# Reordering the ACT and PE work inside the attention/router pipeline step, with the rank matmuls moved into a later step

A Trainium2 kernel in raw Bass, reviewed for correctness before it was run.

## The reference

~~~python
import numpy as np
import jax
import jax.numpy as jnp
def _softmax(x, axis=-1):
    return jax.nn.softmax(x, axis=axis)
def _gelu(x):
    return jax.nn.gelu(x, approximate=True)
def _silu(x):
    return jax.nn.silu(x)
def _sigmoid(x):
    return jax.nn.sigmoid(x)
def _layernorm(x, axis=-1, eps=1e-05):
    m = jnp.mean(x, axis=axis, keepdims=True)
    v = jnp.var(x, axis=axis, keepdims=True)
    return (x - m) / jnp.sqrt(v + eps)
def _scatter_add(tgt, idx, src, axis=0):
    return tgt.at[idx].add(src)
def _segment_sum(src, seg, n):
    return jax.ops.segment_sum(src, seg, n)
kernel_name = 'mk_flamingo_gated_d1_seqx_r8_f89d4c'
def setup_inputs(seed: int=0):
    np.random.seed(seed)
    _w = jnp.asarray
    def _rec_inputs():
        import jax
        import jax.numpy as jnp
        _rk = jax.random.key(seed)
        x = 7.22e-05 + 1 * jax.random.normal(jax.random.fold_in(_rk, 1), (8, 256, 128), jnp.float32)
        _lenS = 256 - jax.random.randint(jax.random.fold_in(_rk, 7), (8,), 0, max(1, 256 // 4) + 1, jnp.int32)
        _lenS2 = 64 - jax.random.randint(jax.random.fold_in(_rk, 8), (8,), 0, max(1, 64 // 4) + 1, jnp.int32)
        _ctx_768P = jax.random.normal(jax.random.fold_in(_rk, 11), (8, 16, 96), jnp.float32)
        _ctx_768c = jax.random.dirichlet(jax.random.fold_in(_rk, 511), 0.3 * jnp.ones((16,), jnp.float32), (8, 64))
        _ctx_768t = jnp.einsum('bsk,bkd->bsd', _ctx_768c, _ctx_768P)
        _ctx_768t = _ctx_768t * jax.lax.rsqrt(jnp.mean(jnp.square(_ctx_768t)) + 1e-12) * 0.953939
        ctx_768 = -0.000191848 + 0.999787 * (_ctx_768t + 0.3 * jax.random.normal(jax.random.fold_in(_rk, 611), (8, 64, 96), jnp.float32))
        _validS = jnp.arange(256)[None, :] < _lenS[:, None]
        _validS2 = jnp.arange(64)[None, :] < _lenS2[:, None]
        _causal = jnp.tril(jnp.ones((256, 256), dtype=bool))
        mask_BxS2_bk0 = jnp.logical_not(jnp.broadcast_to(_validS2[:, :], (8, 64)))
        _g = jax.random.normal(jax.random.fold_in(_rk, 9001), (2, 1), jnp.float32)
        _g = jnp.sign(_g) * jnp.maximum(jnp.abs(_g), 1.0) + (_g == 0) * 1.0
        g_xattn = _g[0]
        g_ffn = _g[1]
        return (x, ctx_768, mask_BxS2_bk0, g_xattn, g_ffn)
    x, ctx_768, mask_BxS2_bk0, g_xattn, g_ffn = _rec_inputs()
    def _L0_xattn_setup():
        import jax, jax.numpy as jnp
        import numpy as np
        HEADS = 8
        DIM_HEAD = 64
        QUERY_DIM = 128
        CONTEXT_DIM = 96
        INNER = HEADS * DIM_HEAD
        key = jax.random.key(seed)
        ks = jax.random.split(key, 8)
        b, n, j = (4, 256, 256)
        x = jax.random.normal(ks[0], (b, n, QUERY_DIM), dtype=jnp.float32)
        context = jax.random.normal(ks[1], (b, j, CONTEXT_DIM), dtype=jnp.float32)
        mask = jax.random.randint(ks[2], (b, j), 0, 2).astype(jnp.bool_)
        W_q = jax.random.normal(ks[3], (QUERY_DIM, INNER), dtype=jnp.float32) / np.sqrt(QUERY_DIM)
        W_k = jax.random.normal(ks[4], (CONTEXT_DIM, INNER), dtype=jnp.float32) / np.sqrt(CONTEXT_DIM)
        W_v = jax.random.normal(ks[5], (CONTEXT_DIM, INNER), dtype=jnp.float32) / np.sqrt(CONTEXT_DIM)
        W_o = jax.random.normal(ks[6], (INNER, QUERY_DIM), dtype=jnp.float32) / np.sqrt(INNER)
        b_o = jax.random.normal(ks[7], (QUERY_DIM,), dtype=jnp.float32) * 0.01
        return {'x': x, 'context': context, 'mask': mask, 'W_q': W_q, 'W_k': W_k, 'W_v': W_v, 'W_o': W_o, 'b_o': b_o}
    _L0_xattn_all = _L0_xattn_setup()
    _L0_xattn_in = {k: v for k, v in _L0_xattn_all.items() if k in ('W_q', 'W_k', 'W_v', 'W_o', 'b_o')}
    del _L0_xattn_all
    def _L0_ffn_setup():
        import jax, jax.numpy as jnp
        import numpy as np
        D = 128
        E = 12
        HS = 2 * D
        HR = 3 * D
        TAU = 1.5
        def _geglu(h):
            a, g = jnp.split(h, 2, axis=-1)
            return a * jax.nn.gelu(g, approximate=False)
        key = jax.random.key(seed)
        ks = jax.random.split(key, 12)
        def xavier(k, shape):
            fan_in, fan_out = (shape[-2], shape[-1])
            lim = jnp.sqrt(6.0 / (fan_in + fan_out))
            return jax.random.uniform(k, shape, jnp.float32, -lim, lim)
        x = jax.random.normal(ks[0], (2, 128, D), jnp.float32)
        Ws1 = xavier(ks[1], (D, 2 * HS))
        bs1 = jnp.zeros((2 * HS,), jnp.float32)
        Ws2 = xavier(ks[2], (HS, D))
        bs2 = jnp.zeros((D,), jnp.float32)
        We1 = xavier(ks[3], (E, D, 2 * HR))
        be1 = jnp.zeros((E, 2 * HR), jnp.float32)
        We2 = xavier(ks[4], (E, HR, D))
        be2 = jnp.zeros((E, D), jnp.float32)
        Wr = xavier(ks[5], (D, E))
        br = jnp.zeros((E,), jnp.float32)
        return {'x': x, 'Ws1': Ws1, 'bs1': bs1, 'Ws2': Ws2, 'bs2': bs2, 'We1': We1, 'be1': be1, 'We2': We2, 'be2': be2, 'Wr': Wr, 'br': br}
    _L0_ffn_all = _L0_ffn_setup()
    _L0_ffn_in = {k: v for k, v in _L0_ffn_all.items() if k in ('Ws1', 'bs1', 'Ws2', 'bs2', 'We1', 'be1', 'We2', 'be2', 'Wr', 'br')}
    del _L0_ffn_all
    return {'x': x, 'ctx_768': ctx_768, 'mask_BxS2_bk0': mask_BxS2_bk0, 'g_xattn': g_xattn, 'g_ffn': g_ffn, 'L0_xattn_W_q': _L0_xattn_in['W_q'], 'L0_xattn_W_k': _L0_xattn_in['W_k'], 'L0_xattn_W_v': _L0_xattn_in['W_v'], 'L0_xattn_W_o': _L0_xattn_in['W_o'], 'L0_xattn_b_o': _L0_xattn_in['b_o'], 'L0_ffn_Ws1': _L0_ffn_in['Ws1'], 'L0_ffn_bs1': _L0_ffn_in['bs1'], 'L0_ffn_Ws2': _L0_ffn_in['Ws2'], 'L0_ffn_bs2': _L0_ffn_in['bs2'], 'L0_ffn_We1': _L0_ffn_in['We1'], 'L0_ffn_be1': _L0_ffn_in['be1'], 'L0_ffn_We2': _L0_ffn_in['We2'], 'L0_ffn_be2': _L0_ffn_in['be2'], 'L0_ffn_Wr': _L0_ffn_in['Wr'], 'L0_ffn_br': _L0_ffn_in['br']}
def reference(x, ctx_768, mask_BxS2_bk0, g_xattn, g_ffn, L0_xattn_W_q, L0_xattn_W_k, L0_xattn_W_v, L0_xattn_W_o, L0_xattn_b_o, L0_ffn_Ws1, L0_ffn_bs1, L0_ffn_Ws2, L0_ffn_bs2, L0_ffn_We1, L0_ffn_be1, L0_ffn_We2, L0_ffn_be2, L0_ffn_Wr, L0_ffn_br):
    import jax
    import jax.numpy as jnp
    def _L0_xattn_ref(x, context, mask, W_q, W_k, W_v, W_o, b_o):
        import jax, jax.numpy as jnp
        import numpy as np
        HEADS = 8
        DIM_HEAD = 64
        QUERY_DIM = 128
        CONTEXT_DIM = 96
        INNER = HEADS * DIM_HEAD
        b, n, _ = x.shape
        j = context.shape[1]
        scale = DIM_HEAD ** (-0.5)
        q = (x @ W_q).reshape(b, n, HEADS, DIM_HEAD)
        k = (context @ W_k).reshape(b, j, HEADS, DIM_HEAD)
        v = (context @ W_v).reshape(b, j, HEADS, DIM_HEAD)
        sim = jnp.einsum('bihd,bjhd->bhij', q, k) * scale
        max_neg = -jnp.finfo(sim.dtype).max
        sim = jnp.where(mask[:, None, None, :], sim, max_neg)
        attn = jax.nn.softmax(sim, axis=-1)
        out = jnp.einsum('bhij,bjhd->bihd', attn, v).reshape(b, n, INNER)
        return out @ W_o + b_o
    def _L0_ffn_ref(x, Ws1, bs1, Ws2, bs2, We1, be1, We2, be2, Wr, br):
        import jax, jax.numpy as jnp
        import numpy as np
        D = 128
        E = 12
        HS = 2 * D
        HR = 3 * D
        TAU = 1.5
        def _geglu(h):
            a, g = jnp.split(h, 2, axis=-1)
            return a * jax.nn.gelu(g, approximate=False)
        B, T, Dm = x.shape
        xf = x.reshape(-1, Dm)
        ys = _geglu(xf @ Ws1 + bs1) @ Ws2 + bs2
        logits = (xf @ Wr + br) / TAU
        top_val, top_idx = jax.lax.top_k(logits, 2)
        top_w = jax.nn.softmax(top_val, axis=-1)
        onehot = jax.nn.one_hot(top_idx, E, dtype=x.dtype)
        w = jnp.einsum('nke,nk->ne', onehot, top_w)
        h = jnp.einsum('nd,edh->enh', xf, We1) + be1[:, None, :]
        act = _geglu(h)
        yE = jnp.einsum('enh,ehd->end', act, We2) + be2[:, None, :]
        yr = jnp.einsum('end,ne->nd', yE, w)
        return (ys + yr).reshape(B, T, Dm)
    x = x + jnp.tanh(g_xattn[0]) * _L0_xattn_ref(_layernorm(x, axis=-1), ctx_768, mask_BxS2_bk0, L0_xattn_W_q, L0_xattn_W_k, L0_xattn_W_v, L0_xattn_W_o, L0_xattn_b_o)
    x = x + jnp.tanh(g_ffn[0]) * _L0_ffn_ref(_layernorm(x, axis=-1), L0_ffn_Ws1, L0_ffn_bs1, L0_ffn_Ws2, L0_ffn_bs2, L0_ffn_We1, L0_ffn_be1, L0_ffn_We2, L0_ffn_be2, L0_ffn_Wr, L0_ffn_br)
    return x
_drawn_inputs = setup_inputs
def setup_inputs(seed=0):
    import zlib
    import numpy as np
    out = dict(_drawn_inputs(seed))
    spreads = {'L0_ffn_bs1': (0.0, 0.1),
     'L0_ffn_bs2': (0.0, 0.1),
     'L0_ffn_be1': (0.0, 0.1),
     'L0_ffn_be2': (0.0, 0.1),
     'L0_ffn_br': (0.0, 0.1)}
    factors = {'L0_xattn_b_o': 4.868}
    for name, (base, spread) in spreads.items():
        noise = np.random.default_rng([zlib.crc32(name.encode()), seed]).standard_normal(out[name].shape)
        drawn = base * np.exp(spread * noise) if base else spread * noise
        out[name] = jnp.asarray(drawn.astype(out[name].dtype))
    for name, factor in factors.items():
        out[name] = (out[name] * factor).astype(out[name].dtype)
    return out
~~~

## The kernel before

This version passed the check below.

Parts that the change does not touch are left out, as marked.

~~~python
from contextlib import ExitStack
import concourse.bass as bass
from concourse import mybir
F32 = mybir.dt.float32
BF16 = mybir.dt.bfloat16
I32 = mybir.dt.int32
U32 = mybir.dt.uint32
U8 = mybir.dt.uint8
ALU = mybir.AluOpType
ACT = mybir.ActivationFunctionType
AX = mybir.AxisListType
P = 128
HEADS = 8
DH = 64
TAU = 1.5
EPS = 1e-5
MASKED = -float(2 ** 120)
NOWHERE = 1 << 20
def flamingo_block(nc, x, ctx, mask, g_xattn, g_ffn, Wq, Wk, Wv, Wo, bo,
                   Ws1, bs1, Ws2, bs2, We1, be1, We2, be2, Wr, br, out):
    B, T, D = x.shape
    KEYS, C = ctx.shape[1:]
    E, _, HE = We1.shape
    HS = Ws1.shape[1]
    HR, HSH = HE // 2, HS // 2
    RC = HR // P
    SC = HSH // P
    TOKENS = B * T
    J = T // P
    NT = B * J
    CAP = TOKENS + P
    ROW = D + 2
    TILES = (2 * TOKENS + E * (P - 1)) // P
    assert D == P and T % P == 0 and HEADS * DH == Wq.shape[1] and HEADS * KEYS == 512
    assert J == 2 and SC == 2 and TILES % 4 == 3 and B % 2 == 0
    slots = nc.dram_tensor("slots", [E * CAP + P, ROW], F32).ap()
    bias_dram = nc.dram_tensor("bias_dram", [E, 3, HE + D], BF16).ap()
    chosen = nc.dram_tensor("chosen", [2 * TOKENS, D], F32).ap()
    with ExitStack() as stack:
        def sb(name, shape, dt=F32):
            return stack.enter_context(nc.sbuf_tensor(name, shape, dt))
        def sem(name):
            return stack.enter_context(nc.semaphore(name))
        bank = [stack.enter_context(nc.psum_tensor(f"bank{i}", [P, 512], F32)) for i in range(8)]
# ... lines 45 to 66 left out
        b_parts = sb("b_parts", [E, 3, HE + D], BF16)
        ident = sb("ident", [P, P])
        before = sb("before", [P, P], BF16)
        ones_b = sb("ones_b", [P, P], BF16)
        one_row = sb("one_row", [P, P], BF16)
        three_rows = sb("three_rows", [P, P], BF16)
# ... lines 73 to 88 left out
        xnT = sb("xnT", [P, 2, J * P])
        x2T = sb("x2T", [P, B, J * P])
        x2T_now = sb("x2T_now", [P, 2, J * P])
        ln2r = sb("ln2r", [P, J])
        smax = sb("smax", [P, 2, J, HEADS])
# ... lines 94 to 113 left out
        rs2 = sb("rs2", [P, 2, J])
        payload = sb("payload", [P, 2, J, 2, ROW])
        lg = sb("lg", [P, J, E])
        top = sb("top", [P, J, 8])
# ... lines 118 to 123 left out
        oh = sb("oh", [P, J, 2, E])
        hot = sb("hot", [P, 2, J, E], BF16)
        seen = sb("seen", [P, B + 1, E], BF16)
        seen_j = sb("seen_j", [P, E], BF16)
        pb = sb("pb", [P, J, E])
# ... lines 129 to 166 left out
        xnT_pe xnT_done scores_pe smax_done shifted_done exp_done ssum_done srec_done norm_done
        prT_pe prT_done pv_pe x1_done st2_done mv2_done ln2_done y2_done q2a q2b q2c q2d gz2_done rs2_done x2T_kept pay_x pay_meta
        res0_done x2T_pe x2T_done logits_pe lg_done top_done topi_done topf_done gd_done ge_done
        gz_done gr_done oh_done hot_done seenj_done seen_done pos_pe pb_done sl_done slotf_done slot_done
        cnt_pe cnt_done chain chain_dve apart_dve apart_pool pad_ready table_done pads_stored
        up_pe gel_done hidS_done yS_pe yS_done
        tokT_pe tokT_done meta_done hid_done hidT_pe hidT_done y_pe yt_done
        fin_a fin_done stored""".split()
        S = {n: sem(n) for n in names}
# ... lines 176 to 189 left out
        def tile_steps(eng, body):
# ... lines 191 to 195 left out
            for i in range(TILES - 1, TILES + 2):
                body(i, i % 4)
        def since(eng, s, first, semaphore, count):
            if not isinstance(s, int) or s >= first:
                eng.wait_ge(semaphore, count)
        def apart(eng, *waits):
            for semaphore, count in waits:
                eng.wait_ge(semaphore, count)
            eng.sem_inc(S["apart_dve" if eng is nc.vector else "apart_pool"], 1)
        def pick(t, b):
            if isinstance(b, int):
                return t[:, b]
# ... lines 208 to 212 left out
        def _(sp):
# ... lines 214 to 251 left out
            def load(k, u):
                since(sp, k, 4, S["tokT_pe"], k - 3)
                since(sp, k, 4, S["meta_done"], k - 3)
                r = sp.value_load(row_i[0:1, bass.ds(k, 1)], min_val=0, max_val=E * CAP)
                sp.dma_start(tok[:, u, :], slots[bass.ds(r, P), :]).then_inc(tile_in[u], 16)
# ... lines 257 to 277 left out
        def _(pool):
            g = nc.gpsimd
            g.memset(ident[:, :], 0.0)
            g.memset(before[:, :], 1.0)
            g.memset(pad_row[:, :], 0.0)
            g.memset(one_row[:, :], 0.0)
            g.memset(three_rows[:, :], 0.0)
            g.memset(ones_b[:, :], 1.0)
            g.memset(eps_c[:, :], EPS)
            g.memset(seen[:, 0, :], 0.0)
            g.memset(tri_e[:, :, :], 1.0)
            g.iota(iota_e[:, :], [[1, E]], base=0, channel_multiplier=0, allow_small_or_imprecise_dtypes=True)
            g.iota(base_e[:, :], [[CAP, E]], base=0, channel_multiplier=0, allow_small_or_imprecise_dtypes=True)
            g.iota(tile_no[:, :], [[1, TILES]], base=0, channel_multiplier=0, allow_small_or_imprecise_dtypes=True)
            g.iota(dest_i[:, :, :, :], [[2 * T, B], [2, J], [1, 2]], base=0, channel_multiplier=2 * J
                   ).then_inc(S["chain"], 1)
            pool.wait_ge(S["chain"], 1)
            g.affine_select(out=ident[:, :], in_=ident[:, :], compare_op=ALU.not_equal, fill=1.0, base=0,
                            pattern=[[-1, P]], channel_multiplier=1)
            g.affine_select(out=before[:, :], in_=before[:, :], compare_op=ALU.is_gt, fill=0.0, base=0,
                            pattern=[[1, P]], channel_multiplier=-1)
            g.affine_select(out=tri_e[:, :, :], in_=tri_e[:, :, :], compare_op=ALU.is_ge, fill=0.0, base=0,
# ... lines 300 to 317 left out
            def step(s, par):
                if on(s, 0):
                    for j in range(J):
                        pool.wait_ge(S["srec_done"], s * J + (j + 1))
                        since(pool, s, 1, S["prT_pe"], s * J + (j - 1))
                        g.tensor_tensor(pr[:, j, :].rearrange("p (h k) -> p h k", h=HEADS),
                                        ex[:, j, :].rearrange("p (h k) -> p h k", h=HEADS),
                                        srec[:, par, j, :].unsqueeze(2).to_broadcast([P, HEADS, KEYS]),
                                        ALU.mult).then_inc(S["norm_done"], 1)
                if on(s, 1):
                    b = s - 1
                    q = 1 - par
                    pool.wait_ge(S["x1_done"], s)
                    g.tensor_tensor(pick(res, b), x1[:, q, :, :], bs2_sb[:, :].unsqueeze(1).to_broadcast([P, J, D]),
                                    ALU.add).then_inc(S["res0_done"], 1)
                    if not isinstance(s, int) or s >= 3:
                        apart(pool, (scat[q], (s - (1 + q)) * (16 * J)))
                    g.tensor_copy(payload[:, q, :, :, D + 1:D + 2].rearrange("p j k o -> p j (k o)").bitcast(I32),
                                  pick(dest_i, b)).then_inc(S["pay_meta"], 1)
                if on(s, 2):
                    b = s - 2
                    apart(pool, (S["slot_done"], s - 1), (S["pay_x"], (s - 1) * J), (S["gr_done"], (s - 1) * 2),
                          (S["pay_meta"], s - 1))
                    for j in range(J):
                        for k in range(2):
                            g.indirect_dma_start(
                                out=slots[:, :],
                                out_offset=bass.IndirectOffsetOnAxis(ap=slot_i[:, par, j, k:k + 1], axis=0),
                                in_=payload[:, par, j, k, :], in_offset=None).then_inc(scat[par], 16)
            steps(pool, step)
            def tile(i, u):
# ... lines 349 to 353 left out
                if on(i, 2, TILES):
                    v = (u - 2) % 4
                    apart(pool, (S["yt_done"], i - 1), (S["meta_done"], i - 1))
                    g.indirect_dma_start(
                        out=chosen[:, :],
                        out_offset=bass.IndirectOffsetOnAxis(ap=meta[:, v, 1:2].bitcast(U32), axis=0),
                        in_=yt[:, v, :], in_offset=None, bounds_check=2 * TOKENS - 1, oob_is_err=False
                    ).then_inc(tile_out[v], 16)
            tile_steps(pool, tile)
        @block.scalar
        def _(act):
            a = nc.scalar
            act.wait_ge(S["ld_small"], 80)
            a.activation(tg[:, :], gates[:, :], ACT.Tanh).then_inc(S["tg_done"], 1)
            act.wait_ge(S["mv1_done"], NT + J)
            act.wait_ge(S["consts"], 1)
            a.activation(sd1[:, :, :], mv1[:, :, :, 1], ACT.Sqrt, bias=eps_c[:, 0:1]).then_inc(S["sd1_done"], 1)
            act.wait_ge(S["setup_pe"], 2)
            a.activation(wkT, bank[1][:, 0:4 * C].rearrange("p (c n) -> p c n", c=4), ACT.Copy
                         ).then_inc(S["setup_act"], 1)
            act.wait_ge(S["setup_pe"], 4)
            a.activation(wvT, bank[3][:, 0:4 * C].rearrange("p (c n) -> p c n", c=4), ACT.Copy
                         ).then_inc(S["setup_act"], 1)
            act.wait_ge(S["setup_pe"], 6)
            a.activation(a_sb[:, 1, :, :], bank[5][0:C, :].rearrange("p (c n) -> p c n", c=4), ACT.Copy
                         ).then_inc(S["setup_act"], 1)
            act.wait_ge(S["setup_pe"], 8)
            a.activation(bvo_sb[:, 1, :, :], bank[7][0:C, :].rearrange("p (c n) -> p c n", c=4), ACT.Copy
                         ).then_inc(S["setup_act"], 1)
            for h in range(1, HEADS, 2):
                act.wait_ge(S["fold_pe"], h + 1)
                a.activation(m_sb[:, :, h, :], bank[h % 4][:, :].rearrange("p (b k) -> p b k", b=B), ACT.Copy
                             ).then_inc(S["fold_evac"], 1)
            for n in range(1, 8, 2):
                act.wait_ge(S["fold_pe"], HEADS + n + 1)
                for half in range(2):
                    ins = a.activation(vw_sb[64:128, n // 2 * 2 + half, :, :],
                                       bank[4 + n % 4][64 * half:64 * half + 64, :].rearrange("p (c n) -> p c n", c=4),
                                       ACT.Copy)
                ins.then_inc(S["fold_evac"], 1)
            def normalise(b, par):
                since(act, b, 2, S["xnT_pe"], b - 1)
                for j in range(J):
                    a.activation(xn[:, par, j, :], pick(x_sb, b)[:, j, :], ACT.Identity,
                                 bias=pick(nb1, b)[:, j:j + 1], scale=pick(rs1, b)[:, j:j + 1]
                                 ).then_inc(S["xn_done"], 1)
            def keep_xnT(b, par):
                act.wait_ge(S["xnT_pe"], b + 1)
                since(act, b, 2, S["scores_pe"], (b - 1) * J)
                a.activation(xnT[:, par, :], bank[4][:, 0:J * P], ACT.Copy).then_inc(S["xnT_done"], 1)
            def exponent(s, j):
                act.wait_ge(S["shifted_done"], s * J + (j + 1))
                since(act, s, 1, S["norm_done"], s * J + (j - 1))
                a.activation(ex[:, j, :], shifted[:, j, :], ACT.Exp, scale=DH ** -0.5).then_inc(S["exp_done"], 1)
            def keep_prT(s, j):
                act.wait_ge(S["prT_pe"], (s - 1) * J + (j + 1))
                since(act, s, 2, S["pv_pe"], (s - 1) * J + (j - 1))
                a.activation(prT[:, j, :, :], bank[2 + j][:, :].rearrange("p (c n) -> p c n", c=4), ACT.Copy
                             ).then_inc(S["prT_done"], 1)
            def step(s, par):
                if on(s, 1):
                    keep_prT(s, 0)
                if on(s, 0):
                    exponent(s, 0)
                if on(s, 1):
                    keep_prT(s, 1)
                if on(s, 2):
                    act.wait_ge(S["x2T_pe"], s - 1)
                    a.activation(x2T_now[:, par, :], bank[5][:, 0:J * P], ACT.Copy).then_inc(S["x2T_done"], 1)
                if on(s, 0):
                    exponent(s, 1)
                if on(s, 2):
                    a.activation(pick(x2T, s - 2), bank[5][:, 0:J * P], ACT.Copy).then_inc(S["x2T_kept"], 1)
                if on(s, 0):
                    normalise(s + 1, 1 - par)
                if on(s, 2):
                    act.wait_ge(S["gd_done"], s - 1)
                    a.activation(ge[:, :], gd[:, :], ACT.Exp, scale=1.0 / TAU).then_inc(S["ge_done"], 1)
                if on(s, 0):
                    keep_xnT(s + 1, 1 - par)
                if on(s, 1):
                    q = 1 - par
                    act.wait_ge(S["mv2_done"], s * J)
                    a.activation(ln2[:, :], mv2[:, :, 1], ACT.Ln, bias=eps_c[:, 0:1]).then_inc(S["ln2_done"], 1)
                    act.wait_ge(S["ln2_done"], s)
                    a.activation(y2[:, :], ln2[:, :], ACT.Exp, scale=-0.5).then_inc(S["y2_done"], 1)
                    act.wait_ge(S["rs2_done"], s)
                    since(act, s, 3, scat[q], (s - (1 + q)) * (16 * J))
                    for j in range(J):
                        a.activation(payload[:, q, j, :, 0:D], x1[:, q, j, :].unsqueeze(1).to_broadcast([P, 2, D]),
                                     ACT.Identity, bias=nb2[:, j:j + 1], scale=ln2r[:, j:j + 1]
                                     ).then_inc(S["pay_x"], 1)
            act.wait_ge(S["rs1_done"], 1)
            normalise(0, 0)
            keep_xnT(0, 0)
            a.add_instruction(mybir.InstLoadActFuncSet(name=nc.get_next_instruction_name(), act_func_set_id=6, ins=[], outs=[]))
            steps(act, step)
            for c in range(4):
                for m in range(SC):
                    n = SC * c + m
                    act.wait_ge(S["up_pe"], n + 1)
                    if n >= 2:
                        act.wait_ge(S["hidS_done"], n - 1)
                    a.activation(gel[:, m, :], bank[m][:, :], ACT.Gelu, bias=bs1_sb[:, SC + m:SC + m + 1]
                                 ).then_inc(S["gel_done"], 1)
            U0 = 4 * SC
            def tile(i, u):
                par = u % 2
                if on(i, 0, TILES):
                    act.wait_ge(S["up_pe"], i + (U0 + 1))
                    if isinstance(i, int) and i < 2:
                        act.wait_ge(S["hidS_done"], U0)
                    else:
                        act.wait_ge(S["hid_done"], i - 1)
                    a.activation(gel[:, par, 0:HR], bank[par][:, 0:HR], ACT.Gelu).then_inc(S["gel_done"], 1)
                if on(i, 2, TILES):
                    v = (u - 2) % 4
                    act.wait_ge(S["y_pe"], i - 1)
                    act.wait_ge(S["meta_done"], i - 1)
                    since(act, i, 6, tile_out[v], (i - (2 + v)) * 4)
                    a.activation(yt[:, v, :], bank[4][:, 0:D], ACT.Copy, scale=meta[:, v, 0:1]
                                 ).then_inc(S["yt_done"], 1)
            tile_steps(act, tile)
        @block.vector
        def _(dve):
            v = nc.vector
            v.memset(x_sb[:, B, :, :], 0.0).then_inc(S["x_spare"], 1)
            dve.wait_ge(S["ld_x"], 16)
            dve.wait_ge(S["x_spare"], 1)
            for t in range(NT + J):
                v.bn_stats(st1[:, t, :], x_sb[:, t // J, t % J, :]).then_inc(S["st1_done"], 1)
            dve.wait_ge(S["st1_done"], NT + J)
            for t in range(NT + J):
                v.bn_aggr(mv1[:, t // J, t % J, :], st1[:, t, :]).then_inc(S["mv1_done"], 1)
            dve.wait_ge(S["setup_pe"], 1)
# ... lines 489 to 530 left out
            def step(s, par):
# ... lines 532 to 534 left out
                if now:
# ... lines 536 to 539 left out
                    for j in range(J):
                        dve.wait_ge(S["smax_done"], s * J + (j + 1))
                        since(dve, s, 1, S["exp_done"], s * J + (j - 1))
                        v.tensor_tensor(shifted[:, j, :].rearrange("p (h k) -> p h k", h=HEADS), sc[j],
                                        smax[:, par, j, :].unsqueeze(2).to_broadcast([P, HEADS, KEYS]), ALU.subtract
# ... lines 545 to 552 left out
                if two:
                    dve.wait_ge(S["logits_pe"], n)
                    v.tensor_tensor(lg[:, :, :], bank[7][:, 0:J * E].rearrange("p (j e) -> p j e", j=J),
                                    br_sb[:, :].unsqueeze(1).to_broadcast([P, J, E]), ALU.add).then_inc(S["lg_done"], 1)
                if now:
                    sum_exp(0)
                if two:
                    apart(dve, (S["lg_done"], n))
                    for j in range(J):
                        v.max(top[:, j, :], lg[:, j, :]).then_inc(S["top_done"], 1)
# ... lines 563 to 582 left out
                if one:
                    dve.wait_ge(S["pv_pe"], s * J)
                    since(dve, s, 3, S["res0_done"], s - 2)
                    if isinstance(s, int) and s == 1:
                        dve.wait_ge(S["xb_done"], B)
                    v.scalar_tensor_tensor(out=x1[:, q, :, :].rearrange("p j d -> p (j d)"), in0=bank[6][:, 0:J * D],
                                           scalar=tg[:, 0:1], in1=pick(xb, s - 1).rearrange("p j d -> p (j d)"),
                                           op0=ALU.mult, op1=ALU.add).then_inc(S["x1_done"], 1)
                if two:
                    dve.wait_ge(S["oh_done"], n)
                    v.tensor_tensor(hot[:, par, :, :], oh[:, :, 0, :], oh[:, :, 1, :], ALU.add).then_inc(S["hot_done"], 1)
                if one:
                    dve.wait_ge(S["x1_done"], s)
                    v.bn_stats(st2[:, 0, :], x1[:, q, 0, :]).then_inc(S["st2_done"], 1)
                if two:
                    dve.wait_ge(S["hot_done"], n)
                    v.tensor_tensor(seen_j[:, :], pick(seen, s - 2), hot[:, par, 0, :], ALU.add
                                    ).then_inc(S["seenj_done"], 1)
                if one:
                    v.bn_stats(st2[:, 1, :], x1[:, q, 1, :]).then_inc(S["st2_done"], 1)
                if two:
                    dve.wait_ge(S["seenj_done"], n)
                    v.tensor_tensor(pick(seen, s - 1), seen_j[:, :], hot[:, par, 1, :], ALU.add
                                    ).then_inc(S["seen_done"], 1)
                if one:
# ... lines 608 to 610 left out
                if two:
                    dve.wait_ge(S["ge_done"], n)
                    v.tensor_scalar(gz[:, :], ge[:, :], 1.0, None, ALU.add).then_inc(S["gz_done"], 1)
                    dve.wait_ge(S["pos_pe"], n)
                    v.tensor_tensor(pb[:, :, :], bank[7][:, 32:32 + J * E].rearrange("p (j e) -> p j e", j=J),
                                    base_e[:, :].unsqueeze(1).to_broadcast([P, J, E]), ALU.add).then_inc(S["pb_done"], 1)
# ... lines 617 to 621 left out
                    dve.wait_ge(S["gz2_done"], n)
                    since(dve, s, 4, scat[par], (s - (2 + par)) * (16 * J))
                    v.tensor_scalar(payload[:, par, :, 0, D:D + 1].rearrange("p j o -> p (j o)"), gr[:, :], tg[:, 1:2],
                                    None, ALU.mult).then_inc(S["gr_done"], 1)
                    v.scalar_tensor_tensor(out=payload[:, par, :, 1, D:D + 1].rearrange("p j o -> p (j o)"),
                                           in0=gr[:, :], scalar=tg[:, 1:2], in1=ge[:, :], op0=ALU.mult,
                                           op1=ALU.mult).then_inc(S["gr_done"], 1)
# ... lines 629 to 641 left out
                if one:
                    dve.wait_ge(S["q2b"], s)
                    v.tensor_scalar(rs2[:, 1, :], rs2[:, 0, :], -0.5, 1.5, ALU.mult, ALU.add).then_inc(S["q2c"], 1)
                    dve.wait_ge(S["q2c"], s)
                    since(dve, s, 2, S["pay_x"], (s - 1) * J)
                    v.tensor_tensor(ln2r[:, :], y2[:, :], rs2[:, 1, :], ALU.mult).then_inc(S["q2d"], 1)
                    dve.wait_ge(S["q2d"], s)
# ... lines 649 to 695 left out
            def tile(i, u):
# ... lines 697 to 699 left out
                if on(i, 1, TILES):
                    dve.wait_ge(S["hidT_pe"], i)
                    since(dve, i, 3, S["y_pe"], i - 2)
                    v.tensor_copy(hidT[:, 1 - par, :], bank[6 - par][:, 0:HR]).then_inc(S["hidT_done"], 1)
                if on(i, 0, TILES):
                    dve.wait_ge(S["gel_done"], i + (U0 + 1))
                    since(dve, i, 2, S["hidT_pe"], i - 1)
                    v.tensor_tensor(hid[:, par, :], bank[2 + par][:, 0:HR], gel[:, par, 0:HR], ALU.mult
                                    ).then_inc(S["hid_done"], 1)
# ... lines 709 to 718 left out
        def _(pe):
# ... lines 720 to 722 left out
            for c in range(4):
                ins = t.transpose(bank[0][:, c * P:(c + 1) * P], wq_sb[:, c, :], ident[:, :])
            ins.then_inc(S["setup_pe"], 1)
            pe.wait_ge(S["ld_wk"], 16)
            for c in range(4):
                ins = t.transpose(bank[1][:, c * C:(c + 1) * C], wk_sb[:, c, :], ident[0:C, 0:C])
            ins.then_inc(S["setup_pe"], 1)
            pe.wait_ge(S["ld_ctx"], 16)
            for c in range(4):
                ins = t.transpose(bank[2][0:C, c * P:(c + 1) * P], ctx_sb[:, c, :], ident[:, :])
            ins.then_inc(S["setup_pe"], 1)
            pe.wait_ge(S["ld_wv"], 16)
            for c in range(4):
                ins = t.transpose(bank[3][:, c * C:(c + 1) * C], wv_sb[:, c, :], ident[0:C, 0:C])
            ins.then_inc(S["setup_pe"], 1)
            pe.wait_ge(S["setup_dve"], 1)
            pe.wait_ge(S["setup_act"], 1)
            for q in range(2):
                for c in range(4):
                    ins = t.matmul(bank[4 + q][0:C, c * P:(c + 1) * P], wkT[64 * q:64 * q + 64, c, :],
                                   wqT[64 * q:64 * q + 64, c, :], start=True, stop=True)
                ins.then_inc(S["setup_pe"], 1)
            pe.wait_ge(S["ld_wo"], 16)
            pe.wait_ge(S["setup_act"], 2)
            for q in range(2):
                for c in range(4):
                    ins = t.matmul(bank[6 + q][0:C, c * P:(c + 1) * P], wvT[64 * q:64 * q + 64, c, :],
                                   wo_sb[64 * q:64 * q + 64, c, :], start=True, stop=True)
                ins.then_inc(S["setup_pe"], 1)
            pe.wait_ge(S["setup_dve"], 3)
            pe.wait_ge(S["setup_act"], 3)
            for h in range(HEADS):
                if h >= 4:
                    pe.wait_ge(S["fold_evac_dve"] if h % 2 == 0 else S["fold_evac"], (h - 4) // 2 + 1)
                t.matmul(bank[h % 4][:, :], a_sb[:, h % 2, h // 2, :], ctxT, start=True, stop=True
                         ).then_inc(S["fold_pe"], 1)
            pe.wait_ge(S["setup_dve"], 4)
            pe.wait_ge(S["setup_act"], 4)
            for n in range(8):
                if n >= 4:
                    pe.wait_ge(S["fold_evac_dve"] if n % 2 == 0 else S["fold_evac"], 4 + (n - 4) // 2 + 1)
                t.matmul(bank[4 + n % 4][:, :], ctxT[:, n // 2 * P:(n // 2 + 1) * P],
                         bvo_sb[:, n % 2, :, :].rearrange("p c n -> p (c n)"), start=True, stop=True
                         ).then_inc(S["fold_pe"], 1)
            pe.wait_ge(S["fold_evac_dve"], 8)
            pe.wait_ge(S["fold_evac"], 8)
            pe.wait_ge(S["mask_done"], 1)
            pe.wait_ge(S["ld_wr"], 16)
            def turn_xn(b, par):
                pe.wait_ge(S["xn_done"], b * J + J)
                for j in range(J):
                    ins = t.transpose(bank[4][:, j * P:(j + 1) * P], xn[:, par, j, :], ident[:, :])
                ins.then_inc(S["xnT_pe"], 1)
            def attend(s, j):
                if j == 0:
                    since(pe, s, 2, S["x1_done"], s - 1)
                pe.wait_ge(S["prT_done"], (s - 1) * J + (j + 1))
                for c in range(4):
                    ins = t.matmul(bank[6][:, j * D:(j + 1) * D], prT[:, j, c, :], pick(vw_sb, s - 1)[:, c, :],
                                   start=(c == 0), stop=(c == 3))
                ins.then_inc(S["pv_pe"], 1)
            def step(s, par):
                if on(s, 0):
                    pe.wait_ge(S["xnT_done"], s + 1)
                    for j in range(J):
                        since(pe, s, 1, S["shifted_done"], s * J + (j - 1))
                        t.matmul(bank[j][:, :], xnT[:, par, j * P:(j + 1) * P],
                                 pick(m_sb, s).rearrange("p h k -> p (h k)"), start=True, stop=False)
                        t.matmul(bank[j][:, :], one_row[:, :],
                                 pick(mask_add, s).unsqueeze(1).to_broadcast([P, HEADS, KEYS]), start=False, stop=True
                                 ).then_inc(S["scores_pe"], 1)
                if on(s, 1):
                    for j in range(J):
                        pe.wait_ge(S["norm_done"], (s - 1) * J + (j + 1))
                        for c in range(4):
                            ins = t.transpose(bank[2 + j][:, c * P:(c + 1) * P], pr[:, j, c * P:(c + 1) * P],
                                              ident[:, :])
                        ins.then_inc(S["prT_pe"], 1)
                if on(s, 2):
                    b = s - 2
                    n = s - 1
                    pe.wait_ge(S["pay_x"], n * J)
                    since(pe, s, 3, S["x2T_kept"], n - 1)
                    for j in range(J):
                        ins = t.transpose(bank[5][:, j * P:(j + 1) * P], payload[:, par, j, 0, 0:D], ident[:, :])
                    ins.then_inc(S["x2T_pe"], 1)
                if on(s, 1):
                    attend(s, 0)
                if on(s, 2):
                    pe.wait_ge(S["x2T_done"], n)
                    since(pe, s, 3, S["pb_done"], n - 1)
                    for j in range(J):
                        ins = t.matmul(bank[7][:, j * E:(j + 1) * E], x2T_now[:, par, j * P:(j + 1) * P], wr_sb[:, :],
                                       start=True, stop=True)
                    ins.then_inc(S["logits_pe"], 1)
                if on(s, 1):
                    attend(s, 1)
                if on(s, 2):
                    pe.wait_ge(S["lg_done"], n)
                    pe.wait_ge(S["hot_done"], n)
                    sv = pick(seen, b)
                    t.matmul(bank[7][:, 32:32 + E], ones_b[:, :], sv, start=True, stop=False)
                    t.matmul(bank[7][:, 32:32 + E], before[:, :], hot[:, par, 0, :], start=False, stop=True)
                    t.matmul(bank[7][:, 32 + E:32 + 2 * E], ones_b[:, :], sv, start=True, stop=False)
                    t.matmul(bank[7][:, 32 + E:32 + 2 * E], ones_b[:, :], hot[:, par, 0, :], start=False, stop=False)
                    t.matmul(bank[7][:, 32 + E:32 + 2 * E], before[:, :], hot[:, par, 1, :], start=False, stop=True
                             ).then_inc(S["pos_pe"], 1)
                if on(s, 0):
                    turn_xn(s + 1, 1 - par)
            turn_xn(0, 0)
            steps(pe, step)
            pe.wait_ge(S["seen_done"], B)
            pe.wait_ge(S["pb_done"], B)
            t.matmul(bank[7][:, 64:64 + E], ones_b[:, :], seen[:, B, :], start=True, stop=True).then_inc(S["cnt_pe"], 1)
            pe.wait_ge(S["ld_ws"], 48)
            pe.wait_ge(S["ld_b3"], 32)
            pe.wait_ge(S["x2T_kept"], B)
            pe.wait_ge(S["shifted_done"], NT)
            pe.wait_ge(S["prT_done"], NT)
            def shared_up(c):
                for m in range(SC):
                    n = SC * c + m
                    if n >= 2:
                        pe.wait_ge(S["hidS_done"], n - 1)
                    xt = x2T[:, 2 * c:2 * c + 2, :].rearrange("p b n -> p (b n)")
                    t.matmul(bank[m][:, :], ws1_sb[:, (SC + m) * P:(SC + m + 1) * P], xt, start=True, stop=True)
                    t.matmul(bank[2 + m][:, :], ws1_sb[:, m * P:(m + 1) * P], xt, start=True, stop=True
                             ).then_inc(S["up_pe"], 1)
            shared_up(0)
            for c in range(4):
                if c < 3:
                    shared_up(c + 1)
                pe.wait_ge(S["hidS_done"], SC * (c + 1))
                if c:
                    pe.wait_ge(S["yS_done"], c)
                for n in range(4):
                    for m in range(SC):
                        ins = t.matmul(bank[4][:, n * D:(n + 1) * D], hid_s[:, m, n * P:(n + 1) * P], ws2_sb[:, m, :],
                                       start=(m == 0), stop=(m == SC - 1))
                ins.then_inc(S["yS_pe"], 1)
            U0 = 4 * SC
            pe.wait_ge(S["ld_we"], 32)
            pe.wait_ge(S["table_done"], 2)
            pe.wait_ge(S["yS_done"], 4)
            pe.wait_ge(S["x1_done"], B)
            pe.wait_ge(S["chain_dve"], 1)
            def turn_tokens(k, u):
                pe.wait_ge(tile_in[u], (k - u) * 4 + 16)
                since(pe, k, 1, S["tokT_done"], k)
                t.transpose(bank[7][:, 0:P], tok[:, u, 0:D], ident[:, :]).then_inc(S["tokT_pe"], 1)
            def tile(i, u):
                par = u % 2
                if on(i, -1, TILES):
                    turn_tokens(i + 1, (u + 1) % 4)
                if on(i, 0, TILES):
                    e = pe.value_load(exp_i[0:1, bass.ds(i, 1)], min_val=0, max_val=E - 1)
                    w = pick(we1_sb, e)
                    bias = pick(b1_3, e)
                    pe.wait_ge(S["tokT_done"], i + 1)
                    if isinstance(i, int) and i < 2:
                        pe.wait_ge(S["hidS_done"], U0)
                    else:
                        pe.wait_ge(S["hid_done"], i - 1)
                    t.matmul(bank[par][:, 0:HR], tokT[:, par, :], w[:, HR:HE], start=True, stop=False)
                    t.matmul(bank[par][:, 0:HR], three_rows[:, :], bias[:, HR:HE], start=False, stop=True)
                    t.matmul(bank[2 + par][:, 0:HR], tokT[:, par, :], w[:, 0:HR], start=True, stop=False)
                    t.matmul(bank[2 + par][:, 0:HR], three_rows[:, :], bias[:, 0:HR], start=False, stop=True
                             ).then_inc(S["up_pe"], 1)
                if on(i, 1, TILES):
                    pe.wait_ge(S["hid_done"], i)
                    since(pe, i, 3, S["hidT_done"], i - 2)
                    for c in range(RC):
                        ins = t.transpose(bank[6 - par][:, c * P:(c + 1) * P], hid[:, 1 - par, c * P:(c + 1) * P],
                                          ident[:, :])
                    ins.then_inc(S["hidT_pe"], 1)
                if on(i, 2, TILES):
                    e = pe.value_load(exp_i[0:1, bass.ds(i - 2, 1)], min_val=0, max_val=E - 1)
                    w = pick(we2_sb, e)
                    pe.wait_ge(S["hidT_done"], i - 1)
                    since(pe, i, 3, S["yt_done"], i - 2)
                    for c in range(RC):
                        t.matmul(bank[4][:, 0:D], hidT[:, par, c * P:(c + 1) * P], w[:, c, :], start=(c == 0),
                                 stop=False)
                    t.matmul(bank[4][:, 0:D], three_rows[:, :], pick(b2_3, e), start=False, stop=True
                             ).then_inc(S["y_pe"], 1)
            turn_tokens(0, 0)
            tile_steps(pe, tile)
_INS = ["x", "ctx_768", "mask_BxS2_bk0", "g_xattn", "g_ffn", "L0_xattn_W_q", "L0_xattn_W_k", "L0_xattn_W_v",
        "L0_xattn_W_o", "L0_xattn_b_o", "L0_ffn_Ws1", "L0_ffn_bs1", "L0_ffn_Ws2", "L0_ffn_bs2", "L0_ffn_We1",
        "L0_ffn_be1", "L0_ffn_We2", "L0_ffn_be2", "L0_ffn_Wr", "L0_ffn_br"]
def kernel(**inputs):
    import numpy as np
    import concourse.bacc as bacc
    from concourse.bass_utils import run_bass_kernel_spmd
    nc = bacc.Bacc("TRN2", target_bir_lowering=False, num_devices=1)
    arrays, args = {}, []
    for name in _INS:
        a = np.ascontiguousarray(inputs[name])
        arrays[f"in_{name}"] = a
        args.append(nc.dram_tensor(f"in_{name}", a.shape, mybir.dt.from_np(a.dtype), kind="ExternalInput").ap())
    shape = inputs["x"].shape
    out = nc.dram_tensor("out_dram", shape, F32, kind="ExternalOutput").ap()
# ... lines 925 to 927 left out
~~~

## The change

The change shortens the critical path of each step of the attention and routing pipeline. ACT normalises the next batch and evacuates its transpose at the head of the step, followed by the `x2T_now` copy, so that scores and router logits can start early. On PE, `turn_xn` and the `x2T` transposes move forward. The matmuls that compute expert positions become a helper `rank`, issued one step later so that PE does not stall on `hot_done` at the end of a step. A closing `rank(B + 2, 0)` handles the last batch.

~~~diff
--- before.py
+++ after.py
@@ -410,28 +410,27 @@
                 since(act, s, 2, S["pv_pe"], (s - 1) * J + (j - 1))
                 a.activation(prT[:, j, :, :], bank[2 + j][:, :].rearrange("p (c n) -> p c n", c=4), ACT.Copy
                              ).then_inc(S["prT_done"], 1)
             def step(s, par):
+                if on(s, 0):
+                    normalise(s + 1, 1 - par)
+                    keep_xnT(s + 1, 1 - par)
+                if on(s, 2):
+                    act.wait_ge(S["x2T_pe"], s - 1)
+                    a.activation(x2T_now[:, par, :], bank[5][:, 0:J * P], ACT.Copy).then_inc(S["x2T_done"], 1)
                 if on(s, 1):
                     keep_prT(s, 0)
                 if on(s, 0):
                     exponent(s, 0)
                 if on(s, 1):
                     keep_prT(s, 1)
                 if on(s, 2):
-                    act.wait_ge(S["x2T_pe"], s - 1)
-                    a.activation(x2T_now[:, par, :], bank[5][:, 0:J * P], ACT.Copy).then_inc(S["x2T_done"], 1)
+                    a.activation(pick(x2T, s - 2), bank[5][:, 0:J * P], ACT.Copy).then_inc(S["x2T_kept"], 1)
                 if on(s, 0):
                     exponent(s, 1)
                 if on(s, 2):
-                    a.activation(pick(x2T, s - 2), bank[5][:, 0:J * P], ACT.Copy).then_inc(S["x2T_kept"], 1)
-                if on(s, 0):
-                    normalise(s + 1, 1 - par)
-                if on(s, 2):
                     act.wait_ge(S["gd_done"], s - 1)
                     a.activation(ge[:, :], gd[:, :], ACT.Exp, scale=1.0 / TAU).then_inc(S["ge_done"], 1)
-                if on(s, 0):
-                    keep_xnT(s + 1, 1 - par)
                 if on(s, 1):
                     q = 1 - par
                     act.wait_ge(S["mv2_done"], s * J)
                     a.activation(ln2[:, :], mv2[:, :, 1], ACT.Ln, bias=eps_c[:, 0:1]).then_inc(S["ln2_done"], 1)
@@ -780,8 +779,19 @@
                 for c in range(4):
                     ins = t.matmul(bank[6][:, j * D:(j + 1) * D], prT[:, j, c, :], pick(vw_sb, s - 1)[:, c, :],
                                    start=(c == 0), stop=(c == 3))
                 ins.then_inc(S["pv_pe"], 1)
+            def rank(s, par):
+                n = s - 2
+                sv = pick(seen, s - 3)
+                pe.wait_ge(S["lg_done"], n)
+                pe.wait_ge(S["hot_done"], n)
+                t.matmul(bank[7][:, 32:32 + E], ones_b[:, :], sv, start=True, stop=False)
+                t.matmul(bank[7][:, 32:32 + E], before[:, :], hot[:, 1 - par, 0, :], start=False, stop=True)
+                t.matmul(bank[7][:, 32 + E:32 + 2 * E], ones_b[:, :], sv, start=True, stop=False)
+                t.matmul(bank[7][:, 32 + E:32 + 2 * E], ones_b[:, :], hot[:, 1 - par, 0, :], start=False, stop=False)
+                t.matmul(bank[7][:, 32 + E:32 + 2 * E], before[:, :], hot[:, 1 - par, 1, :], start=False, stop=True
+                         ).then_inc(S["pos_pe"], 1)
             def step(s, par):
                 if on(s, 0):
                     pe.wait_ge(S["xnT_done"], s + 1)
                     for j in range(J):
@@ -790,48 +800,39 @@
                                  pick(m_sb, s).rearrange("p h k -> p (h k)"), start=True, stop=False)
                         t.matmul(bank[j][:, :], one_row[:, :],
                                  pick(mask_add, s).unsqueeze(1).to_broadcast([P, HEADS, KEYS]), start=False, stop=True
                                  ).then_inc(S["scores_pe"], 1)
+                if on(s, 0):
+                    turn_xn(s + 1, 1 - par)
+                if on(s, 3):
+                    rank(s, par)
+                if on(s, 2):
+                    n = s - 1
+                    pe.wait_ge(S["pay_x"], n * J)
+                    since(pe, s, 3, S["x2T_kept"], n - 1)
+                    for j in range(J):
+                        ins = t.transpose(bank[5][:, j * P:(j + 1) * P], payload[:, par, j, 0, 0:D], ident[:, :])
+                    ins.then_inc(S["x2T_pe"], 1)
                 if on(s, 1):
                     for j in range(J):
                         pe.wait_ge(S["norm_done"], (s - 1) * J + (j + 1))
                         for c in range(4):
                             ins = t.transpose(bank[2 + j][:, c * P:(c + 1) * P], pr[:, j, c * P:(c + 1) * P],
                                               ident[:, :])
                         ins.then_inc(S["prT_pe"], 1)
                 if on(s, 2):
-                    b = s - 2
-                    n = s - 1
-                    pe.wait_ge(S["pay_x"], n * J)
-                    since(pe, s, 3, S["x2T_kept"], n - 1)
-                    for j in range(J):
-                        ins = t.transpose(bank[5][:, j * P:(j + 1) * P], payload[:, par, j, 0, 0:D], ident[:, :])
-                    ins.then_inc(S["x2T_pe"], 1)
-                if on(s, 1):
-                    attend(s, 0)
-                if on(s, 2):
                     pe.wait_ge(S["x2T_done"], n)
                     since(pe, s, 3, S["pb_done"], n - 1)
                     for j in range(J):
                         ins = t.matmul(bank[7][:, j * E:(j + 1) * E], x2T_now[:, par, j * P:(j + 1) * P], wr_sb[:, :],
                                        start=True, stop=True)
                     ins.then_inc(S["logits_pe"], 1)
                 if on(s, 1):
+                    attend(s, 0)
                     attend(s, 1)
-                if on(s, 2):
-                    pe.wait_ge(S["lg_done"], n)
-                    pe.wait_ge(S["hot_done"], n)
-                    sv = pick(seen, b)
-                    t.matmul(bank[7][:, 32:32 + E], ones_b[:, :], sv, start=True, stop=False)
-                    t.matmul(bank[7][:, 32:32 + E], before[:, :], hot[:, par, 0, :], start=False, stop=True)
-                    t.matmul(bank[7][:, 32 + E:32 + 2 * E], ones_b[:, :], sv, start=True, stop=False)
-                    t.matmul(bank[7][:, 32 + E:32 + 2 * E], ones_b[:, :], hot[:, par, 0, :], start=False, stop=False)
-                    t.matmul(bank[7][:, 32 + E:32 + 2 * E], before[:, :], hot[:, par, 1, :], start=False, stop=True
-                             ).then_inc(S["pos_pe"], 1)
-                if on(s, 0):
-                    turn_xn(s + 1, 1 - par)
             turn_xn(0, 0)
             steps(pe, step)
+            rank(B + 2, 0)
             pe.wait_ge(S["seen_done"], B)
             pe.wait_ge(S["pb_done"], B)
             t.matmul(bank[7][:, 64:64 + E], ones_b[:, :], seen[:, B, :], start=True, stop=True).then_inc(S["cnt_pe"], 1)
             pe.wait_ge(S["ld_ws"], 48)
~~~

## The check

The check is the build for the chip, then a run in the instruction-level simulator with its race detector on. The run must end, and the outputs must be finite and agree with the reference within bounds. The ways it can end:

A. it passes
B. a data race: two accesses to the same memory (SBUF, PSUM or DRAM) that nothing orders, a PSUM bank conflict among them
C. a semaphore race: a wait that different increments can meet, or an increment or clear that is not ordered with a wait and can change what the wait sees
D. deadlock or hang: instructions wait on each other for ever, whether the build finds the cycle, the simulator stops, or the run times out
E. NaN or inf turns up in an output or on the way
F. wrong values: finite, but they differ from the reference by more than the check allows
G. a read of memory that was never written or still holds another tile's data, or an access out of bounds
H. the build refuses the kernel: no space, an operand or instruction that the hardware rules do not allow, or a check of the builder such as low-precision accumulation
I. the chip stops the program with an error

## The review, before the run

Notation: step s handles scores for batch s, PV for batch s-1 and routing for batch s-2. The bodies of `steps` and `on` are not shown and are unchanged.

**Rank against the DVE (least trust).** `rank(s, par)` now serves batch s-3 and gives the increment of `pos_pe` numbered s-2. DVE is unchanged. In step s its `two` part still waits for `pos_pe >= n`, and n is s-1, as the matching `logits_pe` wait shows. DVE step s therefore needs the rank in PE step s+1.

In PE step s+1 `turn_xn(s + 1, 1 - par)` stands ahead of `rank`. Take DVE step 2 as the case:
- DVE waits for `pos_pe >= 1`, which `rank(3, 1)` in PE step 3 should give.
- PE step 3 first runs `turn_xn(4, 0)`, which waits for `xn_done >= 4*2+2 = 10`.
- ACT has normalised batches 0 to 3 by the end of its step 2, which makes 8. The last two come from `normalise(4, 0)` at the head of ACT step 3.
- ACT step 2 ends with `act.wait_ge(S["rs2_done"], s)`, so it needs 2. DVE step 1 gave 1.
- The second `rs2_done` must follow the write of `ln2r`, which ACT reads as its scale. In DVE program order that write comes after the `pos_pe` wait of step 2.

DVE waits on PE, PE on ACT, and ACT on DVE. The old order had no such cycle, because rank ran in PE step s.

**First trip of `on(s, 3)`.** The old code needs only steps 0 and 1 peeled. If the runtime loop starts at s=2 and `on` is true for every register value, `rank` also runs at s=2.
- Its waits are then `>= 0`. It reads `seen` at index -1 and `hot[:, 1]`, which DVE first writes in step 3.
- `pos_pe` also runs one ahead. The cycle above disappears, and `pb` takes unwritten data, then the previous batch's rank.
- Rank does not wait for `pb_done`, so it could also overwrite bank 7 during that DVE read.

That reading fails as an out-of-bounds or never-written read, or as NaN. Only the hidden `steps` decides between the two readings.

**Checked and found safe.**
- bank[4]: `scores(s)` waits `xnT_done >= s+1` before `turn_xn(s+1)` overwrites the bank.
- `xnT`: `keep_xnT(s+1)` waits `scores_pe >= s*J`, so the scores of step s-1 have finished with that half.
- `xn`: `normalise(s+1)` waits `xnT_pe >= s`, so the earlier user of that half is done.
- bank[5]: the transposes wait `x2T_kept >= n-1`. Both ACT copies follow `x2T_pe`.
- bank[2+j]: PE passed the `prT_done` waits in the previous step's `attend` calls before it transposes again.
- bank[6]: `attend(s, 0)` still waits `x1_done >= s-1`.
- bank[7]: logits wait `pb_done >= s-2`, and rank waits `lg_done >= s-2`. With the intended counts, PE writes and DVE reads of this bank stay ordered.
- `hot`: DVE rewrites a half two steps later, after its own `pos_pe` wait. `hot[:, 1 - par]` and `seen[s-3]` name the intended batch.
- `n` in the second `on(s, 2)` block of PE is set in the first. The rank accumulation flags and column ranges are as before.
- Tail: `rank(B + 2, 0)` reads `seen[B-1]` and `hot[:, 1]`, which is right for even B. The intended total is B increments.

Numerics are untouched. The failure lies in ordering or in the first trip, so neither reading passes.

Chances: A 4%, B 4%, C 1%, D 53%, E 12%, F 5%, G 15%, H 5%, I 1%.

Forecast: D.

## The result

The version deadlocked.

~~~text
DeadlockException: Deadlock detected!
simulate(): machine quiescent with 23 timeline(s) still parked — deadlock:
  core 0 I-1374: parked on SemWait { wait: SyncWait { sync_type: semaphore, id: 181, ant_name: Some("pos_pe"), wait_mode: sem_ge_imm, wait_value: Some(1), wait_reg: None }, receive_overhead_ns: 7 }
  core 0 I-1376: parked on DeviceAcquire { device: Engine { engine: DVE, component: WAIT_STAGE }, role: OTHER, parts: DeviceParts { mask: 65535, mode: 0 } }
  core 0 I-1378: parked on DeviceAcquire { device: Engine { engine: DVE, component: WAIT_STAGE }, role: OTHER, parts: DeviceParts { mask: 65535, mode: 0 } }
  core 0 I-1380: parked on DeviceAcquire { device: Engine { engine: DVE, component: WAIT_STAGE }, role: OTHER, parts: DeviceParts { mask: 65535, mode: 0 } }
  core 0 I-1381: parked on DeviceAcquire { device: Engine { engine: DVE, component: WAIT_STAGE }, role: OTHER, parts: DeviceParts { mask: 65535, mode: 0 } }
  core 0 I-1383: parked on DeviceAcquire { device: Engine { engine: DVE, component: WAIT_STAGE }, role: OTHER, parts: DeviceParts { mask: 65535, mode: 0 } }
  core 0 I-1385: parked on DeviceAcquire { device: Engine { engine: DVE, component: WAIT_STAGE }, role: OTHER, parts: DeviceParts { mask: 65535, mode: 0 } }
  core 0 I-1387: parked on DeviceAcquire { device: Engine { engine: DVE, component: WAIT_STAGE }, role: OTHER, parts: DeviceParts { mask: 65535, mode: 0 } }
  core 0 I-1389: parked on DeviceAcquire { device: Engine { engine: DVE, component: WAIT_STAGE }, role: OTHER, parts: DeviceParts { mask: 65535, mode: 0 } }
  core 0 I-2150: parked on DeviceAcquire { device: Engine { engine: PE, component: WAIT_STAGE }, role: OTHER, parts: DeviceParts { mask: 65535, mode: 0 } }
  core 0 I-2150: parked on SemWait { wait: SyncWait { sync_type: semaphore, id: 133, ant_name: Some("xn_done"), wait_mode: sem_ge_imm, wait_value: Some(10), wait_reg: None }, receive_overhead_ns: 29 }
  core 0 I-2151: parked on DeviceAcquire { device: Engine { engine: PE, component: WAIT_STAGE }, role: OTHER, parts: DeviceParts { mask: 65535, mode: 0 } }
  core 0 I-2153: parked on DeviceAcquire { device: Engine { engine: PE, component: WAIT_STAGE }, role: OTHER, parts: DeviceParts { mask: 65535, mode: 0 } }
  core 0 I-399: parked on SemWait { wait: SyncWait { sync_type: semaphore, id: 185, ant_name: Some("slot_done"), wait_mode: sem_ge_imm, wait_value: Some(1), wait_reg: None }, receive_overhead_ns: 8 }
[cut]
~~~

## The repair

A later version passed the same check. Against the failing version:

~~~diff
--- before.py
+++ after.py
@@ -407,22 +407,23 @@
                 a.activation(ex[:, j, :], shifted[:, j, :], ACT.Exp, scale=DH ** -0.5).then_inc(S["exp_done"], 1)
             def keep_prT(s, j):
                 act.wait_ge(S["prT_pe"], (s - 1) * J + (j + 1))
                 since(act, s, 2, S["pv_pe"], (s - 1) * J + (j - 1))
                 a.activation(prT[:, j, :, :], bank[2 + j][:, :].rearrange("p (c n) -> p c n", c=4), ACT.Copy
                              ).then_inc(S["prT_done"], 1)
             def step(s, par):
                 if on(s, 0):
                     normalise(s + 1, 1 - par)
-                    keep_xnT(s + 1, 1 - par)
                 if on(s, 2):
                     act.wait_ge(S["x2T_pe"], s - 1)
                     a.activation(x2T_now[:, par, :], bank[5][:, 0:J * P], ACT.Copy).then_inc(S["x2T_done"], 1)
+                if on(s, 0):
+                    keep_xnT(s + 1, 1 - par)
                 if on(s, 1):
                     keep_prT(s, 0)
                 if on(s, 0):
                     exponent(s, 0)
                 if on(s, 1):
                     keep_prT(s, 1)
                 if on(s, 2):
                     a.activation(pick(x2T, s - 2), bank[5][:, 0:J * P], ACT.Copy).then_inc(S["x2T_kept"], 1)
                 if on(s, 0):
@@ -795,29 +796,29 @@
                 if on(s, 0):
                     pe.wait_ge(S["xnT_done"], s + 1)
                     for j in range(J):
                         since(pe, s, 1, S["shifted_done"], s * J + (j - 1))
                         t.matmul(bank[j][:, :], xnT[:, par, j * P:(j + 1) * P],
                                  pick(m_sb, s).rearrange("p h k -> p (h k)"), start=True, stop=False)
                         t.matmul(bank[j][:, :], one_row[:, :],
                                  pick(mask_add, s).unsqueeze(1).to_broadcast([P, HEADS, KEYS]), start=False, stop=True
                                  ).then_inc(S["scores_pe"], 1)
-                if on(s, 0):
-                    turn_xn(s + 1, 1 - par)
                 if on(s, 3):
                     rank(s, par)
                 if on(s, 2):
                     n = s - 1
                     pe.wait_ge(S["pay_x"], n * J)
                     since(pe, s, 3, S["x2T_kept"], n - 1)
                     for j in range(J):
                         ins = t.transpose(bank[5][:, j * P:(j + 1) * P], payload[:, par, j, 0, 0:D], ident[:, :])
                     ins.then_inc(S["x2T_pe"], 1)
+                if on(s, 0):
+                    turn_xn(s + 1, 1 - par)
                 if on(s, 1):
                     for j in range(J):
                         pe.wait_ge(S["norm_done"], (s - 1) * J + (j + 1))
                         for c in range(4):
                             ins = t.transpose(bank[2 + j][:, c * P:(c + 1) * P], pr[:, j, c * P:(c + 1) * P],
                                               ident[:, :])
                         ins.then_inc(S["prT_pe"], 1)
                 if on(s, 2):
                     pe.wait_ge(S["x2T_done"], n)
~~~

## Which parts matter

Each of these was run through the same check:

- only the part of the repair at lines 420 to 420 (from `if on(s, 1):`) of the failing version: failed with a data race ("RaceCondition: Single-core race (core 0) / WRITE(xnT) without proper synchronization with prior op WRITE(xnT) which is Activation instruction #24, but this WRITE is only synchronized with Activation instructions through #23. / Prior Instruction I-772 : ACT Activation wait:S[xnT_pe]>=2 out=[dt.float32@xnT_set+256:[[512, 128], [1, 256]]] in=[dt.float32@bank4_set:[[512, 128], [1, 256]], 0, 1, 0] func=ActivationFunctionType.Copy  update:S[xnT_done]++1")
- only the part of the repair at lines 815 to 815 (from `if on(s, 1):`) of the failing version: failed with a data race ("PsumBankConflict: PSUM bank conflict (core 0): Activation READ(bank4) and the earlier PE WRITE(bank4) both use PSUM bank 4, partitions 0-31, and nothing orders them: the earlier instruction is PE instruction #58 and engine Activation is only synchronized with PE instructions through #56. Two engines may not access one 2048-byte PSUM bank within the same 32-partition quadrant at the same time, reads included and whether or not their bytes overlap (here partitions 0-127 on PE and 0-127 on Activation): the bank is one single-ported RAM per partition and the")
- the repair without its part at lines 416 to 416 (from `keep_xnT(s + 1, 1 - par)`) of the failing version: failed with a data race ("RaceCondition: Single-core race (core 0) / WRITE(xnT) without proper synchronization with prior op WRITE(xnT) which is Activation instruction #24, but this WRITE is only synchronized with Activation instructions through #23. / Prior Instruction I-772 : ACT Activation wait:S[xnT_pe]>=2 out=[dt.float32@xnT_set+256:[[512, 128], [1, 256]]] in=[dt.float32@bank4_set:[[512, 128], [1, 256]], 0, 1, 0] func=ActivationFunctionType.Copy  update:S[xnT_done]++1")
- the repair without its part at lines 804 to 805 (from `if on(s, 0):`) of the failing version: failed with a data race ("PsumBankConflict: PSUM bank conflict (core 0): Activation READ(bank4) and the earlier PE WRITE(bank4) both use PSUM bank 4, partitions 0-31, and nothing orders them: the earlier instruction is PE instruction #58 and engine Activation is only synchronized with PE instructions through #56. Two engines may not access one 2048-byte PSUM bank within the same 32-partition quadrant at the same time, reads included and whether or not their bytes overlap (here partitions 0-127 on PE and 0-127 on Activation): the bank is one single-ported RAM per partition and the")
- only the part of the repair at lines 416 to 416 (from `keep_xnT(s + 1, 1 - par)`) of the failing version: deadlocked, as before
- only the part of the repair at lines 804 to 805 (from `if on(s, 0):`) of the failing version: deadlocked, as before

## Why

The fault is the order inside the PE `step`: `turn_xn(s + 1, 1 - par)` now stands ahead of `rank(s, par)`, while `rank` has moved one step later than the DVE work that waits for it.

**Placing the two printed waits**
- `turn_xn(b, par)` waits for `xn_done` at `b * J + J`. With J = 2, the printed value 10 gives b = 4. That is `turn_xn(s + 1, ...)` in PE step 3.
- DVE waits for `pos_pe` at n. The printed value is 1, the first `two` step. PE sets `n = s - 1` for that block, so this is DVE step 2.

**The cycle**
- The first `pos_pe` increment comes from the last matmul of `rank(3, 1)` in PE step 3. In code order that stands behind `turn_xn(4, 0)`, where PE is parked.
- ACT has given 8 `xn_done` increments for batches 0 to 3. The next two come from `normalise(4, 0)` at the head of ACT step 3.
- DVE passed `dve.wait_ge(S["ge_done"], n)` before parking on `pos_pe`, so ACT has issued the `ge` activation of its step 2. The cross-engine waits left in ACT step 2 are `mv2_done` and then `act.wait_ge(S["rs2_done"], s)` with s = 2.
- DVE step 1 supplied only the first round. In step 2 the `rs2` and `ln2r` lines stand after the `pos_pe` wait, and ACT uses `ln2r` as a scale.

DVE therefore waits for PE, PE for ACT and ACT for DVE. The `slot_done` waiter at 1 is downstream: Pool waits for slots computed from `pb`. The earlier version issued the same matmuls in PE step s, before `turn_xn`, so no cycle formed.

**The repair**

By the code, the PE move cures the fault. `turn_xn` now follows `rank` and the `x2T` transposes. In step 3, `rank` needs `lg_done` and `hot_done` at 1, which DVE gives before its `pos_pe` wait. The transposes need `pay_x` at 4 and `x2T_kept` at 1, both from ACT step 2. DVE can then finish step 2 and ACT reaches `normalise(4, 0)`. This is a real reordering; no check is silenced.

By the code, the ACT move of `keep_xnT` below the `x2T_now` copy does not touch the cycle. Alone it leaves `turn_xn(4, 0)` ahead of `rank(3, 1)`, so the deadlock should stay (not run). The PE move alone should pass (not run): `keep_xnT` waits for `turn_xn` and for the scores of the step before, and what stands ahead of both on PE needs nothing later from ACT. Moving only `rank` above `turn_xn` should also be enough (not run).

**What the part runs show**

Each part is half of a move, so no run tests one whole move by itself.
- With an insertion only, or with a deletion left out, a call runs twice. Two `keep_xnT` calls give the `xnT` write race. Two `turn_xn` calls give the bank 4 conflict.
- With a deletion only, a call is missing. Without `keep_xnT` in the step, `xnT_done` stays at 1 and PE step 1 needs 2. Without `turn_xn` in the step, `xnT_pe` stays at 1 and `keep_xnT(1, 1)` needs 2. Those two runs deadlocked, and by the code for these other reasons; their messages are not shown.

**Not settled**

The message is cut before any ACT line, and the lines holding the `mv2_done` and `rs2_done` increments are left out. ACT's exact parked wait is therefore inferred.

## On a chip

It would hang the chip too: the waits themselves form the cycle. The skill's TensorE page says matmuls start and complete in program order, with only weight loads pulled ahead, so `rank` cannot overtake `turn_xn`; the skill's page on debugging hangs lists an unsatisfiable set of semaphore waits as a cause of hangs.

## The review in hindsight

The review was right in letter and cause. The deciding step was to ask which PE step gives the `pos_pe` increment that DVE step 2 needs, and then to list what stands ahead of `rank` there: "PE step 3 first runs `turn_xn(4, 0)`, which waits for `xn_done >= 4*2+2 = 10`". The tool printed that same value, and `pos_pe` at 1. The review then placed `normalise(4, 0)` behind `rs2_done`, and `ln2r` behind the `pos_pe` wait, which closed the loop.

Its second reading, `rank` running early in a register loop at s = 2, rested on lines left out above. The run excludes it: both parked waits are `sem_ge_imm` with no register, and `pos_pe` never reached 1. The review also left unsaid a single move that by the code breaks the cycle: putting `rank` ahead of `turn_xn`.

## What to carry to other kernels

When a producer is moved into a later pipeline step, list every wait that now stands ahead of it on its own engine, and follow each one back with real counts. If such a wait needs, directly or through other engines, an increment that can come only after the consumer's own wait in the earlier step, the program hangs. The cycle can first appear at the trip where all stages are active, so number the steps from the first one that has the consumer's wait. When a call is moved, test the deletion and the insertion together, because either half alone can fail for reasons of its own.
